# A change to a kernel

A Trainium2 kernel in raw Bass for eight cores. Each change is traced through the code before it is run; then its result is given, and at the end why.

## The inputs

From the reference program:

~~~python
kernel_name = 'mk_prb_d1_jaxref_1024_c98eac'
def setup_inputs(seed: int = 0):
    np.random.seed(seed)
    _w = jnp.asarray
    def _L0_attn_setup():
        import jax, jax.numpy as jnp
        import numpy as np
        DIM = 1024
        HEADS = 16
        DIM_HEAD = 64
        INNER = HEADS * DIM_HEAD
        SEQ = 4096
        BATCH = 1
        key = jax.random.key(seed)
        ks = jax.random.split(key, 6)
        s = 0.02
        return {'x': jax.random.normal(ks[0], (BATCH, SEQ, DIM), dtype=jnp.float32), 'Wq': jax.random.normal(ks[1], (DIM, INNER), dtype=jnp.float32) * s, 'Wk': jax.random.normal(ks[2], (DIM, INNER), dtype=jnp.float32) * s, 'Wv': jax.random.normal(ks[3], (DIM, INNER), dtype=jnp.float32) * s, 'Wo': jax.random.normal(ks[4], (INNER, DIM), dtype=jnp.float32) * s, 'bo': jax.random.normal(ks[5], (DIM,), dtype=jnp.float32) * s}
    _L0_attn_in = _L0_attn_setup()
    def _L0_ffn_setup():
        import jax, jax.numpy as jnp
        import numpy as np
        D_MODEL = 1024
        FFN = 1024
        N_EXPERTS = 8
        N_SHARED = 1
        TOP_K = 2
        B, S = (2, 2048)
        def _swiglu(h):
            a, b = jnp.split(h, 2, axis=-1)
            return jax.nn.silu(a) * b
        key = jax.random.key(seed)
        ks = jax.random.split(key, 12)
        sc = 0.02
        return {'x': jax.random.normal(ks[0], (B, S, D_MODEL), dtype=jnp.float32), 'gate_w': jax.random.normal(ks[1], (D_MODEL, N_EXPERTS), dtype=jnp.float32) * sc, 'gate_b': jnp.zeros((N_EXPERTS,), dtype=jnp.float32), 'sw1': jax.random.normal(ks[2], (N_SHARED, D_MODEL, 2 * FFN), dtype=jnp.float32) * sc, 'sb1': jnp.zeros((N_SHARED, 2 * FFN), dtype=jnp.float32), 'sw2': jax.random.normal(ks[3], (N_SHARED, FFN, D_MODEL), dtype=jnp.float32) * sc, 'sb2': jnp.zeros((N_SHARED, D_MODEL), dtype=jnp.float32), 'rw1': jax.random.normal(ks[4], (N_EXPERTS, D_MODEL, 2 * FFN), dtype=jnp.float32) * sc, 'rb1': jnp.zeros((N_EXPERTS, 2 * FFN), dtype=jnp.float32), 'rw2': jax.random.normal(ks[5], (N_EXPERTS, FFN, D_MODEL), dtype=jnp.float32) * sc, 'rb2': jnp.zeros((N_EXPERTS, D_MODEL), dtype=jnp.float32)}
    _L0_ffn_in = _L0_ffn_setup()
    _d = {
        "L0_attn_x": _L0_attn_in["x"],
        "L0_attn_Wq": _L0_attn_in["Wq"],
        "L0_attn_Wk": _L0_attn_in["Wk"],
        "L0_attn_Wv": _L0_attn_in["Wv"],
        "L0_attn_Wo": _L0_attn_in["Wo"],
        "L0_attn_bo": _L0_attn_in["bo"],
        "L0_ffn_gate_w": _L0_ffn_in["gate_w"],
        "L0_ffn_gate_b": _L0_ffn_in["gate_b"],
        "L0_ffn_sw1": _L0_ffn_in["sw1"],
        "L0_ffn_sb1": _L0_ffn_in["sb1"],
        "L0_ffn_sw2": _L0_ffn_in["sw2"],
        "L0_ffn_sb2": _L0_ffn_in["sb2"],
        "L0_ffn_rw1": _L0_ffn_in["rw1"],
        "L0_ffn_rb1": _L0_ffn_in["rb1"],
        "L0_ffn_rw2": _L0_ffn_in["rw2"],
        "L0_ffn_rb2": _L0_ffn_in["rb2"],
    }
    _x0 = _d["L0_attn_x"]
    _d["L0_attn_x"] = jax.random.normal(jax.random.fold_in(jax.random.key(seed), 1), (32, 2048, 1024), dtype=_x0.dtype)
    del _x0
    return _d
~~~

## The kernel

This version passes the check below. Parts that the changes do not touch are left out, as marked.

~~~python
from contextlib import ExitStack
import numpy as np
import ml_dtypes
import concourse.bass as bass
import concourse.mybir as mybir
from concourse.bass_utils import run_bass_kernel_spmd
import concourse.bass_utils as _bu
if not getattr(_bu, "_ldw_patched", False):
    _orig_run_command = _bu.run_command
    def _run_command_ldw(argv, **kw):
        argv = ["--enable-ldw-opt=true" if a == "--enable-ldw-opt=false" else a
                for a in argv]
        return _orig_run_command(argv, **kw)
    _bu.run_command = _run_command_ldw
    _bu._ldw_patched = True
F32 = mybir.dt.float32
BF16 = mybir.dt.bfloat16
I32 = mybir.dt.int32
AF = mybir.ActivationFunctionType
ALU = mybir.AluOpType
AX = mybir.AxisListType
N_CORES = 8
SEQ = 2048
D = 1024
NSEQ = 4
NT = SEQ // 128
EPS = 1e-5
BETA = 0.125
TOK = NSEQ * SEQ
BLK = 256
GRP = BLK // 128
HELD = 3
NBLK = 2 * TOK // BLK + 7
NQ = NBLK * BLK // 128
SPARE = 512
class Sig:
    def __init__(self, nc, ctx, name, table):
        self.sem = ctx.enter_context(nc.semaphore(name))
        self.n = 0
        self.table = table.setdefault(name, {})
    def mark(self, key, by=1):
        self.n += by
        self.table[key] = self.n
        return by
    def at(self, key):
        return self.table.get(key, 1)
def build_once(counts):
    n_seq = NSEQ
    nc = bass.Bass("TRN2", target_bir_lowering=False)
    x = nc.dram_tensor("x", [n_seq, SEQ, D], F32, kind="ExternalInput").ap()
    out = nc.dram_tensor("out", [TOK + SPARE, D], F32, kind="ExternalOutput").ap()
    wq = nc.dram_tensor("wq_pre", [8, 128, 8, 128], F32, kind="ExternalInput").ap()
    wk = nc.dram_tensor("wk_pre", [8, 128, 8, 128], F32, kind="ExternalInput").ap()
    wv = nc.dram_tensor("wv", [D, D], F32, kind="ExternalInput").ap()
    wo = nc.dram_tensor("wo", [D, D], F32, kind="ExternalInput").ap()
    bo = nc.dram_tensor("bo", [1, D], F32, kind="ExternalInput").ap()
    gw = nc.dram_tensor("gw_pre", [128, 8, 8], F32, kind="ExternalInput").ap()
    gb = nc.dram_tensor("gb", [1, 8], F32, kind="ExternalInput").ap()
    w1 = nc.dram_tensor("sw1_pre", [8, 128, 8, 2, 128], F32, kind="ExternalInput").ap()
    b1 = nc.dram_tensor("sb1_pre", [128, 16], F32, kind="ExternalInput").ap()
    w2 = nc.dram_tensor("sw2_pre", [8, 128, D], F32, kind="ExternalInput").ap()
    rw1 = nc.dram_tensor("rw1_pre", [1024, 16384], F32, kind="ExternalInput").ap()
    rb1 = nc.dram_tensor("rb1_pre", [1024, 16], F32, kind="ExternalInput").ap()
    rw2 = nc.dram_tensor("rw2_pre", [1024, 8192], F32, kind="ExternalInput").ap()
    rw1c = nc.dram_tensor("rw1_bf16", [1024, 16384], BF16).ap()
    rw2c = nc.dram_tensor("rw2_bf16", [1024, 8192], BF16).ap()
    xn_d = nc.dram_tensor("xn_rows", [TOK + SPARE, D], BF16).ap()
    slot_d = nc.dram_tensor("slot_rows", [128 * NQ, 2], I32).ap()
    rb2 = nc.dram_tensor("rb2", [8, D], F32, kind="ExternalInput").ap()
    sb2 = nc.dram_tensor("sb2", [1, D], F32, kind="ExternalInput").ap()
# ... lines 71 to 88 left out
    ident_h = nc.inline_tensor(np.eye(128, dtype=np.float32), name="identf")
# ... lines 90 to 92 left out
    with ctx:
        reserve = 212800
        nc.alloc_sbuf_tensor("manual_reserve", [128, reserve], mybir.dt.uint8)
        base = 16512
        off = [0]
        def sb(name, shape, dtype):
            nbytes = int(np.prod(shape[1:])) * (2 if dtype == BF16 else 4)
            o = (off[0] + 63) // 64 * 64
            t = nc.alloc_sbuf_tensor_at(name, shape, dtype, offset=base + o)
            off[0] = o + nbytes
            return t
        identf = sb("identf_sb", [128, 128], F32)
# ... lines 105 to 129 left out
        cw = sb("cw", [128, NT, 8], F32)
        cwT = sb("cwT", [10, SEQ], BF16)
# ... lines 132 to 138 left out
        AVT = sb("AVT", [128, 8, SEQ], BF16)
# ... lines 140 to 156 left out
        QT = sb("QT", [128, 2, SEQ], BF16)
        KT = sb("KT", [128, 2, SEQ], BF16)
# ... lines 159 to 209 left out
        pA = nc.alloc_psum_tensor("pA", [128, 2048], F32)
        pB = nc.alloc_psum_tensor("pB", [128, 2048], F32)
        def bank(i):
            return (pA if i < 4 else pB)[:, (i % 4) * 512:(i % 4) * 512 + 512]
        def pair(i):
            return (pA if i < 2 else pB)[:, (i % 2) * 1024:(i % 2) * 1024 + 1024]
        def sig(name):
            return Sig(nc, ctx, name, counts)
# ... lines 218 to 234 left out
        wq_in = [sig(f"wq_in{i}") for i in range(2)]
        wk_in = [sig(f"wk_in{i}") for i in range(2)]
# ... lines 237 to 249 left out
        cwT_ps = sig("cwT_ps")
# ... lines 251 to 259 left out
        v_sb = sig("v_sb")
# ... lines 261 to 271 left out
        top_dve = sig("top_dve")
# ... lines 273 to 275 left out
        cwT_done = sig("cwT_done")
        qk_sb = sig("qk_sb")
# ... lines 278 to 284 left out
        ry_sb = sig("ry_sb")
        slots = [(b, c) for b in range(4) for c in range(4 * b + 4)]
        block_end = [2 * (b + 1) * (b + 2) - 1 for b in range(4)]
        def skipped(i):
            b, c = slots[i]
            return max(0, c - 4 * b) * 128
        def diagonal(i):
            b, c = slots[i]
            return c >= 4 * b
        def back(hp, i, n):
            if i >= n:
                return hp, i - n
            return (hp - 1, i - n + 40) if hp > 0 else None
        def qk(k):
            return k % 2 == 0, slice((k // 2) * 512, (k // 2) * 512 + 512)
        def sync_prog(e):
            e.dma_start(out=identf[:, :], in_=ident_h.ap()).then_inc(first_in.sem, first_in.mark(0, 16))
            e.dma_start(out=gw_sb[:, :, :], in_=gw).then_inc(first_in.sem, first_in.mark("all", 16))
            def load_x(s, g):
                for i in range(4):
                    t, k = 4 * g + i, (g % 2) * 4 + i
                    e.dma_start(out=xr[:, k, :], in_=x[s, t * 128:(t + 1) * 128, :]).then_inc(
                        x_in[k].sem, x_in[k].mark((s, g), 16))
            def load_xo(s, t):
                k = t % 4
                e.dma_start(out=xo[:, k, :], in_=x[s, t * 128:(t + 1) * 128, :]).then_inc(
                    xo_in[k].sem, xo_in[k].mark((s, t), 16))
            load_x(0, 0)
            load_x(0, 1)
            e.dma_start(out=identb[:, :], in_=ident_bh.ap()).then_inc(const_in.sem, const_in.mark(1, 16))
            e.dma_start(out=below_sb[:, :], in_=below_h.ap()).then_inc(const_in.sem, const_in.mark(2, 16))
            e.dma_start(out=every_sb[:, :], in_=every_h.ap()).then_inc(const_in.sem, const_in.mark(3, 16))
            e.dma_start(out=tab_sb[:, :], in_=tab_h.ap()).then_inc(const_in.sem, const_in.mark(4, 16))
            e.dma_start(out=trimask[:, :], in_=tri_h.ap()).then_inc(const_in.sem, const_in.mark(5, 16))
            e.dma_start(out=gb_sb[:, :], in_=gb.rearrange("o e -> e o")).then_inc(const_in.sem, const_in.mark(9, 16))
            e.dma_start(out=payi[:, :, :, :], in_=token_h.ap().rearrange("p (a b c) -> p a b c", a=64, b=2)).then_inc(
                const_in.sem, const_in.mark(10, 16))
            e.dma_start(out=biasT[:, :], in_=b1).then_inc(const_in.sem, const_in.mark("all", 16))
            e.dma_start(out=slot_d, in_=spare_h.ap()).then_inc(spare_in.sem, spare_in.mark(0, 16))
            e.dma_start(out=xn_d[TOK:TOK + SPARE, :], in_=zero_h.ap()).then_inc(spare_in.sem, spare_in.mark("all", 16))
            for s in range(n_seq):
                if s > 0:
                    for k in range(4):
                        e.wait_ge(out_done[k].sem, out_done[k].at((s - 1, 12 + k)))
                    load_x(s, 1)
                for g in (2, 3):
                    e.wait_ge(xT_ps.sem, xT_ps.at((s, g - 2, 7)))
                    for i in range(4):
                        k = (g % 2) * 4 + i
                        e.wait_ge(xn_out[k].sem, xn_out[k].at((s, g - 2)))
                    load_x(s, g)
                e.wait_ge(s_done.sem, s_done.at((s, 7, 39)))
                if s + 1 < n_seq:
                    load_x(s + 1, 0)
                e.wait_ge(av_done.sem, av_done.at((s, 7, 39)))
                for t in range(4):
                    load_xo(s, t)
                for t in range(NT):
                    row = s * SEQ + t * 128
                    e.wait_ge(acc_y.sem, acc_y.at((s, t)))
                    e.dma_start(out=out[row:row + 128, :], in_=xo[:, t % 4, :]).then_inc(
                        out_done[t % 4].sem, out_done[t % 4].mark((s, t), 16))
                    if 2 <= t < NT - 2:
                        e.wait_ge(out_done[(t - 2) % 4].sem, out_done[(t - 2) % 4].at((s, t - 2)))
                        load_xo(s, t + 2)
        def pool_prog(e):
# ... lines 351 to 353 left out
            def load_qk(s, n):
                i = n % 2
                e.dma_start(out=wqb[:, i, :, :], in_=wq[n, :, :, :]).then_inc(wq_in[i].sem, wq_in[i].mark((s, n), 16))
                e.dma_start(out=wkb[:, i, :, :], in_=wk[n, :, :, :]).then_inc(wk_in[i].sem, wk_in[i].mark((s, n), 16))
            def load_w1(s, pr):
                i = pr % 2
                e.dma_start(out=w1b[:, i, :, :, :], in_=w1[pr, :, :, :, :]).then_inc(
                    w1_in[i].sem, w1_in[i].mark((s, pr), 16))
            def scatter(t):
                for k in range(2):
                    e.indirect_dma_start(
                        out=slot_d, out_offset=bass.IndirectOffsetOnAxis(ap=pos_i[:, k, t:t + 1], axis=0),
                        in_=payi[:, t, k, :], in_offset=None).then_inc(slot_out.sem, slot_out.mark((t, k), 16))
            mask = trimask[:, :]
            mask = bass.AP(mask.tensor, mask.offset, [list(mask.ap[0]), [0, 2], list(mask.ap[1])])
            def weights(s, hp):
                if hp == 0:
                    e.wait_ge(xnT_done.sem, xnT_done.at((s, 3, 7)))
                    e.wait_ge(gate_mm.sem, gate_mm.at((s, 3, 7)))
                    e.dma_start(out=wo_sb[:, :, :], in_=wo.rearrange("(c p) d -> p c d", p=128)).then_inc(
                        wo_in.sem, wo_in.mark(s, 16))
                if hp < 6:
                    e.wait_ge(p_done.sem, p_done.at((s, hp, 7)))
                    load_qk(s, hp + 2)
                elif hp == 7:
                    e.wait_ge(p_done.sem, p_done.at((s, 7, 7)))
                    load_w1(s, 0)
                    load_w1(s, 1)
                r0 = (s * 8 + hp) * 32
                e.dma_start(out=rw1c[r0:r0 + 32, :].rearrange("p (a b) -> p a b", b=2048),
                            in_=rw1[r0:r0 + 32, :].rearrange("p (a b) -> p a b", b=2048)).then_inc(
                    conv_in.sem, conv_in.mark((s, hp, 0), 16))
                e.dma_start(out=rw2c[r0:r0 + 32, :].rearrange("p (a b) -> p a b", b=2048),
                            in_=rw2[r0:r0 + 32, :].rearrange("p (a b) -> p a b", b=2048)).then_inc(
                    conv_in.sem, conv_in.mark((s, hp, 1), 16))
            for s in range(n_seq):
# ... lines 390 to 396 left out
                for g in range(4):
# ... lines 398 to 403 left out
                    if g == 0:
                        if s > 0:
                            e.wait_ge(y_done.sem, y_done.at((s - 1, NT - 1)))
                        e.memset(V_sb[:, :, :, 1, :], 1.0).then_inc(ones_set.sem, ones_set.mark(s))
                if s == 0:
                    e.wait_ge(const_in.sem, const_in.at("all"))
                for hp in range(8):
                    for i in range(40):
                        if diagonal(i):
                            o = skipped(i)
                            eb = expT[:, (40 * hp + i) % 8, :, o:o + 128]
                            e.wait_ge(exp_done.sem, exp_done.at((s, hp, i)))
                            e.tensor_tensor(eb, eb, mask, op=ALU.mult).then_inc(
                                mask_done.sem, mask_done.mark((s, hp, i)))
                        if i == 12:
                            weights(s, hp)
                        if last and (hp, i) == (2, 35):
                            e.wait_ge(spare_in.sem, spare_in.at("all"))
                            e.wait_ge(pay_done.sem, pay_done.at((s, 1)))
                            e.wait_ge(rank_dve.sem, rank_dve.at("pos"))
                        if last and hp > 2 and i in (13, 15, 17, 25, 27, 29, 31, 33):
                            scatter(8 * (hp - 3) + (i - 13) // 2 - (0 if i < 20 else 3))
                e.wait_ge(av_done.sem, av_done.at((s, 7, 39)))
                e.dma_start(out=w2b[:, :, :], in_=w2.rearrange("c p d -> p c d")).then_inc(
# ... lines 428 to 439 left out
            def load_w1(j):
                i = j % HELD
                e.indirect_dma_start(
                    out=rw1_sb[:, i, :], out_offset=None, in_=rw1c,
                    in_offset=bass.IndirectOffsetOnAxis(ap=wrow[:, j:j + 1], axis=0),
                    bounds_check=last_row, oob_is_err=False).then_inc(rw1_in[i].sem, rw1_in[i].mark((j, 0), 16))
                e.indirect_dma_start(
                    out=rb1_sb[:, i, :], out_offset=None, in_=rb1,
                    in_offset=bass.IndirectOffsetOnAxis(ap=wrow[:, j:j + 1], axis=0),
                    bounds_check=last_row, oob_is_err=False).then_inc(rw1_in[i].sem, rw1_in[i].mark(j, 16))
            def load_w2(j):
                i = j % HELD
                e.indirect_dma_start(
                    out=rw2_sb[i][:, :], out_offset=None, in_=rw2c,
                    in_offset=bass.IndirectOffsetOnAxis(ap=wrow[:, j:j + 1], axis=0),
                    bounds_check=last_row, oob_is_err=False).then_inc(rw2_in[i].sem, rw2_in[i].mark(j, 16))
            def load_x(j):
                i = j % 2
                for g in range(GRP):
                    e.indirect_dma_start(
                        out=xg[:, i, g, :], out_offset=None, in_=xn_d,
                        in_offset=bass.IndirectOffsetOnAxis(ap=sloti[:, GRP * j + g, 0:1], axis=0)).then_inc(
                        xg_in[i].sem, xg_in[i].mark((j, g), 16))
            def add_y(j):
                if j > 0:
                    e.wait_ge(ry_out.sem, 16 * GRP * j)
                for g in range(GRP):
                    e.wait_ge(ry_sb.sem, ry_sb.at((j, g)))
                    e.indirect_dma_start(
                        out=out, out_offset=bass.IndirectOffsetOnAxis(ap=sloti[:, GRP * j + g, 0:1], axis=0),
                        in_=ry[j % 2][:, g, :], in_offset=None, compute_op=ALU.add).then_inc(ry_out.sem, ry_out.mark((j, g), 16))
# ... lines 471 to 476 left out
            load_x(1)
            e.wait_ge(y_done.sem, y_done.at((n_seq - 1, NT - 1)))
            for j in range(1, HELD):
                load_w1(j)
# ... lines 481 to 501 left out
        def pe_prog(e):
            e.wait_ge(first_in.sem, first_in.at("all"))
            for s in range(n_seq):
                def turn_x(g, kc):
                    m = g * 8 + kc
                    if kc == 0:
                        e.wait_ge(xn_done.sem, xn_done.at((s, 4 * g + 3)))
                    if m >= 3:
                        e.wait_ge(xnf_done.sem, xnf_done.at((s, (m - 3) // 8, (m - 3) % 8)))
                    elif s > 0:
                        e.wait_ge(acc_y.sem, acc_y.at((s - 1, 12 + m // 2)))
                    for i in range(4):
                        mm = e.transpose(bank(m % 3)[:, i * 128:(i + 1) * 128],
                                         xr[:, (g % 2) * 4 + i, kc * 128:(kc + 1) * 128], identf[:, :])
                    mm.then_inc(xT_ps.sem, xT_ps.mark((s, g, kc)))
                def gate(g, kc):
                    e.wait_ge(xnf_done.sem, xnf_done.at((s, g, kc)))
                    if kc == 0 and g > 0:
                        e.wait_ge(glog_done.sem, glog_done.at((s, g - 1)))
                    e.matmul(bank(3)[0:8, :], gw_sb[:, kc, :], xnTf[:, kc, :], start=(kc == 0), stop=(kc == 7),
                             skip_group_check=True).then_inc(gate_mm.sem, gate_mm.mark((s, g, kc)))
                def turn_gate(g):
                    e.wait_ge(gsb_done.sem, gsb_done.at((s, g)))
                    for i in range(4):
                        mm = e.transpose(bank(3)[:, i * 8:i * 8 + 8], gsb[:, i * 128:(i + 1) * 128], identf[0:8, 0:8])
                    mm.then_inc(glT_ps.sem, glT_ps.mark((s, g)))
                def values(g, i):
                    t = 4 * g + i
                    if t == 0:
                        e.wait_ge(wv_in.sem, wv_in.at(s))
                    if t >= 2:
                        e.wait_ge(v_sb.sem, v_sb.at((s, t - 2)))
                    elif s > 0:
                        e.wait_ge(acc_y.sem, acc_y.at((s - 1, 14 + t)))
                    e.wait_ge(xnT_done.sem, xnT_done.at((s, g, 7)))
                    for kc in range(8):
                        for nb in range(2):
                            mm = e.matmul(pair(2 + t % 2)[:, nb * 512:(nb + 1) * 512],
                                          xnT[:, kc, t * 128:(t + 1) * 128],
                                          wv_sb[:, kc, nb * 512:(nb + 1) * 512],
                                          start=(kc == 0), stop=(kc == 7))
                    mm.then_inc(v_done.sem, v_done.mark((s, t)))
                for g in range(5):
                    for i in range(4):
# ... lines 546 to 555 left out
                        if g < 4 and i > 0:
                            gate(g, 2 * i)
                            gate(g, 2 * i + 1)
                def project(hp, k, kcs, to):
                    queries, tokens = qk(k)
                    w = wqb if queries else wkb
                    for kc in kcs:
                        mm = e.matmul(to, w[:, hp % 2, kc, :], xnT[:, kc, tokens], start=(kc == 0), stop=(kc == 7),
                                      skip_group_check=True)
                    if kcs[-1] == 7:
                        mm.then_inc(p_done.sem, p_done.mark((s, hp, k)))
                e.wait_ge(wq_in[0].sem, wq_in[0].at((s, 0)))
                e.wait_ge(wk_in[0].sem, wk_in[0].at((s, 0)))
                e.wait_ge(xnf_done.sem, xnf_done.at((s, 3, 7)))
                for k in range(8):
                    if k >= 3:
                        e.wait_ge(qk_sb.sem, qk_sb.at((s, 0, k - 3)))
                    project(0, k, range(8), bank(k % 3))
                def score(hp, i):
                    b, c = slots[i]
                    o = skipped(i)
                    sc = pair(i % 2)
                    if back(hp, i, 2) is not None:
                        e.wait_ge(exp_done.sem, exp_done.at((s,) + back(hp, i, 2)))
                    e.matmul(sc[:, o:512], KT[0:64, hp % 2, c * 128:(c + 1) * 128],
                             QT[0:64, hp % 2, b * 512 + o:(b + 1) * 512], start=True, stop=True, skip_group_check=True)
                    e.matmul(sc[:, 512 + o:1024], KT[64:128, hp % 2, c * 128:(c + 1) * 128],
                             QT[64:128, hp % 2, b * 512 + o:(b + 1) * 512], start=True, stop=True,
                             skip_group_check=True).then_inc(s_done.sem, s_done.mark((s, hp, i)))
                def av(hp, i):
                    b, c = slots[i]
                    o = skipped(i)
                    if c >= 4 * b:
                        e.wait_ge(mask_done.sem, mask_done.at((s, hp, i)))
                    else:
                        e.wait_ge(exp_done.sem, exp_done.at((s, hp, i)))
                    for hh in range(2):
                        u = 2 * (4 * hp + b) + hh
                        if c == 0 and u >= 3:
                            n, h = divmod(u - 3, 2)
                            e.wait_ge(avc_done.sem, avc_done.at((s, n // 4, n % 4, h)))
                        mm = e.matmul(bank(4 + u % 3)[:, o:512],
                                      V_sb[:, c, hp, hh:hh + 2, :].rearrange("p a d -> p (a d)"),
                                      expT[:, (40 * hp + i) % 8, hh, o:512], start=(c == 0), stop=(c == 4 * b + 3),
                                      skip_group_check=True)
                    mm.then_inc(av_done.sem, av_done.mark((s, hp, i)))
                e.wait_ge(v_sb.sem, v_sb.at((s, NT - 1)))
                e.wait_ge(glog_done.sem, glog_done.at((s, 3)))
                e.wait_ge(qk_sb.sem, qk_sb.at((s, 0, 7)))
                e.wait_ge(ones_set.sem, ones_set.at(s))
                for hp in range(8):
                    if hp < 7:
                        e.wait_ge(wq_in[(hp + 1) % 2].sem, wq_in[(hp + 1) % 2].at((s, hp + 1)))
                        e.wait_ge(wk_in[(hp + 1) % 2].sem, wk_in[(hp + 1) % 2].at((s, hp + 1)))
                    if hp > 0:
                        e.wait_ge(qk_sb.sem, qk_sb.at((s, hp, 7)))
                    for i in range(40):
                        score(hp, i)
                        ago = back(hp, i, 2)
                        if ago is not None:
                            if slots[ago[1]][1] == 1:
                                av(ago[0], ago[1] - 1)
                            if slots[ago[1]][1] > 0:
                                av(*ago)
                        if hp < 7 and i % 5 < 3:
                            k, r = divmod(i, 5)
                            if r == 0 and k > 0:
                                e.wait_ge(qk_sb.sem, qk_sb.at((s, hp + 1, k - 1)))
                            if s == n_seq - 1 and (hp, i) == (1, 20):
                                e.wait_ge(rank_dve.sem, rank_dve.at("within"))
                            if s == n_seq - 1 and (hp, i) == (1, 25):
                                e.wait_ge(rank_dve.sem, rank_dve.at("copied"))
                            project(hp + 1, k, range(3 * r, min(3 * r + 3, 8)), bank(7))
                        if s == n_seq - 1 and (hp, i) == (1, 19):
                            e.wait_ge(member_done.sem, member_done.at(0))
                            e.wait_ge(qk_sb.sem, qk_sb.at((s, 2, 3)))
                            e.matmul(bank(7), below_sb[:, :], member[:, :], start=True, stop=True,
                                     skip_group_check=True).then_inc(rank_ps.sem, rank_ps.mark("within"))
                        if s == n_seq - 1 and (hp, i) == (1, 24):
                            e.wait_ge(qk_sb.sem, qk_sb.at((s, 2, 4)))
                            e.matmul(bank(7), every_sb[:, :], member[:, :], start=True, stop=True,
                                     skip_group_check=True).then_inc(rank_ps.sem, rank_ps.mark("every"))
                av(7, 38)
                av(7, 39)
                for pr in range(8):
                    i = pr % 2
                    e.wait_ge(w1_in[i].sem, w1_in[i].at((s, pr)))
                    if pr > 0:
                        e.wait_ge(silu_done.sem, silu_done.at((s, pr - 1)))
                    else:
                        e.wait_ge(exp_done.sem, exp_done.at((s, 7, 39)))
                    for kc in range(8):
                        for nb in range(4):
                            mm = e.matmul(pA[:, nb * 512:(nb + 1) * 512], w1b[:, i, kc, 0, :],
                                          xnT[:, kc, nb * 512:(nb + 1) * 512], start=(kc == 0), stop=(kc == 7))
                    mm.then_inc(a_done.sem, a_done.mark((s, pr)))
                    if pr > 0:
                        e.wait_ge(g_done.sem, g_done.at((s, pr - 1)))
                    else:
                        e.wait_ge(avc_done.sem, avc_done.at((s, 7, 3, 1)))
                        e.wait_ge(top_dve.sem, top_dve.at((s, "cw")))
                        for t in range(NT):
                            mm = e.transpose(pB[0:8, t * 128:(t + 1) * 128], cw[:, t, :], identf[:, :])
                        mm.then_inc(cwT_ps.sem, cwT_ps.mark(s))
                        e.wait_ge(cwT_done.sem, cwT_done.at(s))
                    for kc in range(8):
                        for nb in range(4):
                            mm = e.matmul(pB[:, nb * 512:(nb + 1) * 512], w1b[:, i, kc, 1, :],
                                          xnT[:, kc, nb * 512:(nb + 1) * 512], start=(kc == 0), stop=(kc == 7))
                    mm.then_inc(b_done.sem, b_done.mark((s, pr)))
                e.wait_ge(silu_done.sem, silu_done.at((s, 7)))
                e.wait_ge(wo_in.sem, wo_in.at(s))
                e.wait_ge(avT_done.sem, avT_done.at((s, 7, 3)))
                e.wait_ge(bias_in.sem, bias_in.at("all"))
                for t in range(NT):
                    wp = pair(t % 4)
                    if t == 2:
# ... lines 673 to 688 left out
                    for nb in range(2):
                        mm = e.matmul(wp[:, nb * 512:(nb + 1) * 512], cwT[0:10, t * 128:(t + 1) * 128],
                                      rows_sb[0:10, nb * 512:(nb + 1) * 512], start=False, stop=True,
                                      skip_group_check=True)
                    mm.then_inc(y_done.sem, y_done.mark((s, t)))
            e.wait_ge(acc_y.sem, acc_y.at((n_seq - 1, NT - 1)))
            def turn(j):
                e.wait_ge(xg_in[j % 2].sem, xg_in[j % 2].at((j, GRP - 1)))
                for k in range(2):
# ... lines 698 to 702 left out
                    for i in range(4):
                        for g in range(GRP):
                            mm = e.transpose(to[:, i * BLK + g * 128:i * BLK + (g + 1) * 128],
                                             xg[:, j % 2, g, (4 * k + i) * 128:(4 * k + i + 1) * 128], identb[:, :])
                    mm.then_inc(xgT_ps.sem, xgT_ps.mark((j, k)))
            turn(0)
            for j in range(NBLK):
# ... lines 710 to 712 left out
                for pr in range(8):
# ... lines 714 to 717 left out
                    for kc in range(8):
                        c0 = kc * 2048 + pr * 128
                        mm = e.matmul(pA[:, ao:ao + BLK], rw1_sb[:, h, c0:c0 + 128], xgT[:, i, kc, :],
                                      start=(kc == 0), stop=(kc == 7))
                    mm.then_inc(ra_done.sem, ra_done.mark((j, pr)))
                    if n >= 2:
                        e.wait_ge(rg_done.sem, n - 1)
                    for kc in range(8):
                        c0 = kc * 2048 + 1024 + pr * 128
                        mm = e.matmul(pA[:, 1024 + ao:1024 + ao + BLK], rw1_sb[:, h, c0:c0 + 128], xgT[:, i, kc, :],
                                      start=(kc == 0), stop=(kc == 7))
                    mm.then_inc(rb_mm.sem, rb_mm.mark((j, pr)))
                if j + 1 < NBLK:
                    turn(j + 1)
                e.wait_ge(rw2_in[h].sem, rw2_in[h].at(j))
                e.wait_ge(rg_done.sem, rg_done.at((j, 7)))
                for g in range(GRP):
                    if j > 0:
                        e.wait_ge(ry_sb.sem, ry_sb.at((j - 1, g)))
                    for fc in range(8):
                        for nb in range(2):
                            mm = e.matmul(pair(2 + g)[:, nb * 512:(nb + 1) * 512],
                                          rgT[:, i, fc, g * 128:(g + 1) * 128],
                                          rw2_sb[h][:, fc * 1024 + nb * 512:fc * 1024 + (nb + 1) * 512],
                                          start=(fc == 0), stop=(fc == 7))
                    mm.then_inc(ry_done.sem, ry_done.mark((j, g)))
        def act_prog(e):
            def scale(s, g):
                e.wait_ge(stat_done.sem, stat_done.at((s, 4 * g + 3)))
                e.activation(lnv[:, :], mv[:, 4 * g:4 * g + 4, 1], AF.Ln, bias=epsc[:, :]).then_inc(
                    ln_done.sem, ln_done.mark((s, g)))
                e.wait_ge(ln_done.sem, ln_done.at((s, g)))
                e.activation(rstd[:, 4 * g:4 * g + 4], lnv[:, :], AF.Exp, scale=-0.5).then_inc(
                    rstd_done.sem, rstd_done.mark((s, g)))
# ... lines 752 to 815 left out
        def bc16(ap2d):
            return bass.AP(ap2d.tensor, ap2d.offset, [list(d) for d in ap2d.ap] + [[0, 8]])
        def ranks(e):
            def step(key):
                return rank_dve.sem, rank_dve.mark(key)
            def steady():
                e.wait_ge(rank_dve.sem, rank_dve.n)
# ... lines 823 to 835 left out
            def over_last(ap, n):
                return bass.AP(ap.tensor, ap.offset, [list(d) for d in ap.ap] + [[0, n]])
            def over_first(ap, n):
                d = [list(x) for x in ap.ap]
                return bass.AP(ap.tensor, ap.offset, [d[0], [0, n]] + d[1:])
            f1v = first[:, :, :].rearrange("p t x -> p x t")
            f2v = second[:, :, :].rearrange("p t x -> p x t")
            e.wait_ge(rank_ps.sem, rank_ps.at("within"))
            e.tensor_copy(rank[:, 2, :], bank(7)).then_inc(*step("within"))
            yield
            e.wait_ge(rank_ps.sem, rank_ps.at("every"))
            e.tensor_copy(rank[:, 0, :], bank(7)).then_inc(*step("copied"))
            yield
            steady()
# ... lines 850 to 892 left out
            steady()
            e.tensor_scalar(block_e, block_e, 7.0, 128.0, op0=ALU.min, op1=ALU.mult).then_inc(*step("w2"))
            steady()
            e.tensor_tensor(same[:, HELD:NBLK], block_e[:, HELD:NBLK], block_e[:, 0:NBLK - HELD],
# ... lines 897 to 903 left out
        def dve_prog(e):
# ... lines 905 to 908 left out
            e.memset(epsc[:, :], EPS).then_inc(dve_set.sem, dve_set.mark("eps"))
            e.memset(cwT[:, :], 1.0).then_inc(dve_set.sem, dve_set.mark("cwT"))
            def stats(s, t):
                g, i = divmod(t, 4)
                k = (g % 2) * 4 + i
                e.wait_ge(x_in[k].sem, x_in[k].at((s, g)))
                e.bn_stats(bn[:, i, 0, :], xr[:, k, 0:512]).then_inc(bn_done.sem, bn_done.mark((s, t, 0)))
                e.bn_stats(bn[:, i, 1, :], xr[:, k, 512:1024]).then_inc(bn_done.sem, bn_done.mark((s, t, 1)))
                e.wait_ge(bn_done.sem, bn_done.n)
                e.bn_aggr(mv[:, t, :], bn[:, i, :, :]).then_inc(stat_done.sem, stat_done.mark((s, t)))
            def normed(s, t):
                g, i = divmod(t, 4)
                k = (g % 2) * 4 + i
                e.wait_ge(rstd_done.sem, rstd_done.at((s, g)))
                e.tensor_scalar(xr[:, k, :], xr[:, k, :], mv[:, t, 0:1], rstd[:, t:t + 1],
                                op0=ALU.subtract, op1=ALU.mult).then_inc(xn_done.sem, xn_done.mark((s, t)))
# ... lines 925 to 928 left out
            for s in range(n_seq):
                def logits(g):
                    e.wait_ge(glT_ps.sem, glT_ps.at((s, g)))
                    e.tensor_copy(glog[:, 4 * g:4 * g + 4, :],
                                  bank(3)[:, 0:32].rearrange("p (a x) -> p a x", a=4)).then_inc(
                        glog_done.sem, glog_done.mark((s, g)))
                for g in range(4):
                    for kc in range(8):
# ... lines 937 to 939 left out
                        if g > 0:
                            e.wait_ge(gate_mm.sem, gate_mm.at((s, g - 1, kc)))
                            e.wait_ge(xnT_done.sem, xnT_done.at((s, g - 1, kc)))
                        e.tensor_copy(xnTf[:, kc, :], bank((g * 8 + kc) % 3)).then_inc(
                            xnf_done.sem, xnf_done.mark((s, g, kc)))
                        if g < 3:
# ... lines 946 to 959 left out
                    if (s, g) == (0, 0):
                        e.wait_ge(const_in.sem, const_in.at("all"))
                    e.tensor_scalar(gsb[:, :], bank(3)[0:8, :], gb_sb[:, :], None, op0=ALU.add).then_inc(
                        gsb_done.sem, gsb_done.mark((s, g)))
                logits(3)
                def evacuate(hp, k, frm):
                    queries, tokens = qk(k)
                    e.wait_ge(p_done.sem, p_done.at((s, hp, k)))
                    if queries:
                        e.tensor_scalar(QT[:, hp % 2, tokens], frm, BETA, None, op0=ALU.mult).then_inc(
                            qk_sb.sem, qk_sb.mark((s, hp, k)))
                    else:
                        e.tensor_copy(KT[:, hp % 2, tokens], frm).then_inc(qk_sb.sem, qk_sb.mark((s, hp, k)))
                for k in range(4):
                    e.wait_ge(xn_out[k].sem, xn_out[k].at((s, 2)))
                for k in range(8):
                    evacuate(0, k, bank(k % 3))
                g3 = glog[:, :, :]
                e.wait_ge(glog_done.sem, glog_done.n)
                e.reduce_max(mx3, g3, axis=AX.X, negate=True).then_inc(top_dve.sem, top_dve.mark((s, "max")))
                e.wait_ge(top_dve.sem, top_dve.n)
                e.tensor_tensor(probs, g3, bc16(mxa), op=ALU.add).then_inc(top_dve.sem, top_dve.mark((s, "shift")))
                def first_of_max(srcv, fdst, w):
# ... lines 983 to 1003 left out
                def choose():
# ... lines 1005 to 1011 left out
                    e.wait_ge(top_dve.sem, top_dve.n)
                    e.tensor_copy(first[:, s * NT:(s + 1) * NT, :], f1).then_inc(top_dve.sem, top_dve.mark((s, "f1")))
                    if s == 0:
                        e.wait_ge(const_in.sem, const_in.at("all"))
                    e.tensor_copy(payf[:, s * NT:(s + 1) * NT, 0, 1], mxa).then_inc(pay_done.sem, pay_done.mark((s, 0)))
                    yield
                    e.tensor_scalar(c1, f1, -2.0, None, op0=ALU.mult).then_inc(top_dve.sem, top_dve.mark((s, "m0")))
# ... lines 1019 to 1022 left out
                    e.wait_ge(top_dve.sem, top_dve.n)
                    e.tensor_copy(second[:, s * NT:(s + 1) * NT, :], c2).then_inc(top_dve.sem, top_dve.mark((s, "f2")))
                    e.tensor_copy(payf[:, s * NT:(s + 1) * NT, 1, 1], mxa).then_inc(pay_done.sem, pay_done.mark((s, 1)))
                    e.tensor_tensor(f1, f1, c2, op=ALU.add).then_inc(top_dve.sem, top_dve.mark((s, "both")))
                    e.wait_ge(top_dve.sem, top_dve.n)
                    e.tensor_tensor(cw[:, :, :], probs, f1, op=ALU.mult).then_inc(top_dve.sem, top_dve.mark((s, "cw")))
                    yield
                choice = choose()
                ranking = ranks(e)
                def norm(hp, b, part):
                    n = 4 * hp + b
                    bank0, bank1 = bank(4 + 2 * n % 3), bank(4 + (2 * n + 1) % 3)
                    if part == 0:
                        e.wait_ge(av_done.sem, av_done.at((s, hp, block_end[b])))
                        if avT_done.n:
                            e.wait_ge(avT_done.sem, avT_done.n)
                        e.transpose(sums[0:64, :], bank0[64:128, :]).then_inc(norm_dve.sem, norm_dve.mark((s, n, "t0")))
                        e.tensor_copy(avS[0:64, :], bank0[0:64, :]).then_inc(avc_done.sem, avc_done.mark((s, hp, b, 0)))
                    elif part == 1:
                        e.transpose(sums[64:128, :], bank1[0:64, :]).then_inc(
                            norm_dve.sem, norm_dve.mark((s, n, "t1")))
                        e.tensor_copy(avS[64:128, :], bank1[64:128, :]).then_inc(
                            avc_done.sem, avc_done.mark((s, hp, b, 1)))
                    else:
                        e.wait_ge(norm_dve.sem, norm_dve.n)
                        e.reciprocal(r16[:, :], sums[:, :].rearrange("p (i c) -> p i c", c=32)[:, :, 0]).then_inc(
                            norm_dve.sem, norm_dve.mark((s, n, "r")))
                        e.wait_ge(norm_dve.sem, norm_dve.n)
                        spread = bass.AP(r16[:, :].tensor, r16[:, :].offset, [list(d) for d in r16[:, :].ap] + [[0, 32]])
                        e.transpose(rcp[:, :].rearrange("p (i c) -> p i c", c=32), spread).then_inc(
                            norm_dve.sem, norm_dve.mark((s, n, "tr")))
                        e.wait_ge(norm_dve.sem, norm_dve.n)
                        e.wait_ge(avc_done.sem, avc_done.n)
                        e.tensor_tensor(AVT[:, hp, b * 512:(b + 1) * 512], avS[:, :], rcp[:, :], op=ALU.mult).then_inc(
                            avT_done.sem, avT_done.mark((s, hp, b)))
                for hp in range(8):
                    for i in range(40):
                        if hp < 7 and i % 5 == 3:
                            evacuate(hp + 1, i // 5, bank(7))
                        for part in range(3):
                            ago = back(hp, i, 2 + part)
                            if ago is not None and ago[1] in block_end:
                                norm(ago[0], block_end.index(ago[1]), part)
                        if hp == 0 and i in (19, 29):
                            next(choice)
                        if s == n_seq - 1 and (hp, i) == (0, 34):
                            e.wait_ge(top_dve.sem, top_dve.at((n_seq - 1, "f2")))
                            e.tensor_tensor(member[:, :].rearrange("p (x t) -> p x t", t=64), first[:, :, :].rearrange("p t x -> p x t"),
                                            second[:, :, :].rearrange("p t x -> p x t"), op=ALU.add).then_inc(
                                member_done.sem, member_done.mark(0))
                        if s == n_seq - 1 and (hp, i) in ((1, 19), (1, 24), (1, 29), (1, 34), (2, 19), (2, 29)):
                            next(ranking)
                for part in range(3):
                    norm(7, 3, part)
                e.wait_ge(cwT_ps.sem, cwT_ps.at(s))
                e.tensor_copy(cwT[0:8, :], pB[0:8, :]).then_inc(cwT_done.sem, cwT_done.mark(s))
                for pr in range(8):
                    e.wait_ge(b_done.sem, b_done.at((s, pr)))
                    e.wait_ge(silu_done.sem, silu_done.at((s, pr)))
                    e.scalar_tensor_tensor(gT[:, pr, :], pB[:, 0:2048], biasT[:, pr + 8:pr + 9],
                                           sa[:, :], op0=ALU.add, op1=ALU.mult).then_inc(
                        g_done.sem, g_done.mark((s, pr)))
                    if pr == 3 and s + 1 < n_seq:
                        for t in range(4):
                            stats(s + 1, t)
# ... lines 1088 to 1095 left out
            def turned(j):
                for k in range(2):
                    e.wait_ge(xgT_ps.sem, xgT_ps.at((j, k)))
                    if j > 1 and k == 0:
                        e.wait_ge(rb_mm.sem, rb_mm.at((j - 2, 7)))
                    e.tensor_copy(xgT[:, j % 2, 4 * k:4 * k + 4, :],
                                  pA[:, k * 1024:k * 1024 + 512].bitcast(BF16).rearrange("p (a b) -> p a b", b=BLK)).then_inc(
                        xgT_done.sem, xgT_done.mark((j, k)))
# ... lines 1104 to 1124 left out
def build_program():
    counts = {}
    build_once(counts)
    return build_once(counts)
_PROG_CACHE = {}
def _get_prog(n_seq=NSEQ):
    if n_seq not in _PROG_CACHE:
        _PROG_CACHE[n_seq] = build_program()
    return _PROG_CACHE[n_seq]
# ... lines 1134 to 1171 left out
def kernel(**inputs):
    x = np.ascontiguousarray(inputs["L0_attn_x"], np.float32)
    w = _prep_weights(inputs)
    nc = _get_prog(NSEQ)
    in_maps = []
    for c in range(N_CORES):
        m = dict(w)
        m["x"] = np.ascontiguousarray(x[c * NSEQ:(c + 1) * NSEQ])
        in_maps.append(m)
    res = run_bass_kernel_spmd(nc, in_maps, core_ids=list(range(N_CORES)))
    outs = [res.results[c]["out"][:TOK].reshape(NSEQ, SEQ, D) for c in range(N_CORES)]
    return np.concatenate(outs, axis=0)
~~~

## The check

Each version is built for the chip and then run in the instruction-level simulator with its race detector on. The run must end, and the outputs must be finite and agree with the reference within bounds. A version can fail by a data race, a semaphore race, a deadlock, NaN or inf, wrong values, a read of memory that it has not written, or a refusal by the build. The simulator fills memory that was never written with NaN and refuses most reads of bytes that still belong to an earlier tile. The race detector takes semaphore waits and drains, with what follows from them, as order. Queue order serves between TensorE's matmuls and transposes, except in the row-tile case below; on another engine it does not order a compute instruction's write after an earlier compute instruction's read, whatever the distance. It also counts as data races, when nothing orders them, two engines on one PSUM bank and 32-partition quadrant, reads included; two matmuls from different row tiles of one tiling mode into one bank and quadrant; and two Pool instructions in which different Q7 cores both read or both write the same 16 partitions, the cores being counted from each operand's start partition. A wait on an engine's compute instruction covers its earlier compute instructions. Most reads of SBUF or PSUM bytes last written under another tensor's name are refused, padding included.

## Change 1, to the kernel above

~~~diff
--- before.py
+++ after.py
@@ -295,6 +295,8 @@
             if i >= n:
                 return hp, i - n
             return (hp - 1, i - n + 40) if hp > 0 else None
+        def due(hp, i):
+            return divmod(8 * hp + 4 + i // 5, 8)
         def qk(k):
             return k % 2 == 0, slice((k // 2) * 512, (k // 2) * 512 + 512)
         def sync_prog(e):
@@ -415,7 +417,7 @@
                             e.wait_ge(exp_done.sem, exp_done.at((s, hp, i)))
                             e.tensor_tensor(eb, eb, mask, op=ALU.mult).then_inc(
                                 mask_done.sem, mask_done.mark((s, hp, i)))
-                        if i == 12:
+                        if i == 24:
                             weights(s, hp)
                         if last and (hp, i) == (2, 35):
                             e.wait_ge(spare_in.sem, spare_in.at("all"))
@@ -567,10 +569,10 @@
                 e.wait_ge(wq_in[0].sem, wq_in[0].at((s, 0)))
                 e.wait_ge(wk_in[0].sem, wk_in[0].at((s, 0)))
                 e.wait_ge(xnf_done.sem, xnf_done.at((s, 3, 7)))
-                for k in range(8):
-                    if k >= 3:
-                        e.wait_ge(qk_sb.sem, qk_sb.at((s, 0, k - 3)))
-                    project(0, k, range(8), bank(k % 3))
+                for k in range(4):
+                    if k == 3:
+                        e.wait_ge(v_sb.sem, v_sb.at((s, NT - 2)))
+                    project(0, k, range(8), bank(k if k < 3 else 4))
                 def score(hp, i):
                     b, c = slots[i]
                     o = skipped(i)
@@ -601,15 +603,12 @@
                     mm.then_inc(av_done.sem, av_done.mark((s, hp, i)))
                 e.wait_ge(v_sb.sem, v_sb.at((s, NT - 1)))
                 e.wait_ge(glog_done.sem, glog_done.at((s, 3)))
-                e.wait_ge(qk_sb.sem, qk_sb.at((s, 0, 7)))
+                e.wait_ge(qk_sb.sem, qk_sb.at((s, 0, 2)))
                 e.wait_ge(ones_set.sem, ones_set.at(s))
                 for hp in range(8):
-                    if hp < 7:
-                        e.wait_ge(wq_in[(hp + 1) % 2].sem, wq_in[(hp + 1) % 2].at((s, hp + 1)))
-                        e.wait_ge(wk_in[(hp + 1) % 2].sem, wk_in[(hp + 1) % 2].at((s, hp + 1)))
-                    if hp > 0:
-                        e.wait_ge(qk_sb.sem, qk_sb.at((s, hp, 7)))
                     for i in range(40):
+                        if slots[i][1] == 0 and (hp, i) != (0, 0):
+                            e.wait_ge(qk_sb.sem, qk_sb.at((s, hp, 2 * slots[i][0] + 1)))
                         score(hp, i)
                         ago = back(hp, i, 2)
                         if ago is not None:
@@ -617,22 +616,36 @@
                                 av(ago[0], ago[1] - 1)
                             if slots[ago[1]][1] > 0:
                                 av(*ago)
-                        if hp < 7 and i % 5 < 3:
-                            k, r = divmod(i, 5)
-                            if r == 0 and k > 0:
-                                e.wait_ge(qk_sb.sem, qk_sb.at((s, hp + 1, k - 1)))
+                        ph, k = due(hp, i)
+                        if ph < 8 and i % 5 < 3:
+                            r = i % 5
+                            if r == 0:
+                                e.wait_ge(qk_sb.sem, qk_sb.at((s, ph, k - 1) if k else (s, ph - 1, 7)))
+                                if k == 0:
+                                    e.wait_ge(wq_in[ph % 2].sem, wq_in[ph % 2].at((s, ph)))
+                                    e.wait_ge(wk_in[ph % 2].sem, wk_in[ph % 2].at((s, ph)))
                             if s == n_seq - 1 and (hp, i) == (1, 20):
                                 e.wait_ge(rank_dve.sem, rank_dve.at("within"))
                             if s == n_seq - 1 and (hp, i) == (1, 25):
                                 e.wait_ge(rank_dve.sem, rank_dve.at("copied"))
-                            project(hp + 1, k, range(3 * r, min(3 * r + 3, 8)), bank(7))
+                            project(ph, k, range(3 * r, min(3 * r + 3, 8)), bank(7))
+                        if hp == 7 and i in (29, 31, 33, 35):
+                            q = (i - 29) // 2
+                            e.wait_ge(top_dve.sem, top_dve.at((s, "cw")))
+                            if q > 0:
+                                e.wait_ge(cwT_done.sem, cwT_done.at((s, q - 1)))
+                            else:
+                                e.wait_ge(qk_sb.sem, qk_sb.at((s, 7, 7)))
+                            for t in range(4 * q, 4 * q + 4):
+                                mm = e.transpose(bank(7)[0:8, (t % 4) * 128:(t % 4 + 1) * 128], cw[:, t, :], identf[:, :])
+                            mm.then_inc(cwT_ps.sem, cwT_ps.mark((s, q)))
                         if s == n_seq - 1 and (hp, i) == (1, 19):
                             e.wait_ge(member_done.sem, member_done.at(0))
-                            e.wait_ge(qk_sb.sem, qk_sb.at((s, 2, 3)))
+                            e.wait_ge(qk_sb.sem, qk_sb.at((s, 1, 7)))
                             e.matmul(bank(7), below_sb[:, :], member[:, :], start=True, stop=True,
                                      skip_group_check=True).then_inc(rank_ps.sem, rank_ps.mark("within"))
                         if s == n_seq - 1 and (hp, i) == (1, 24):
-                            e.wait_ge(qk_sb.sem, qk_sb.at((s, 2, 4)))
+                            e.wait_ge(qk_sb.sem, qk_sb.at((s, 2, 0)))
                             e.matmul(bank(7), every_sb[:, :], member[:, :], start=True, stop=True,
                                      skip_group_check=True).then_inc(rank_ps.sem, rank_ps.mark("every"))
                 av(7, 38)
@@ -653,11 +666,7 @@
                         e.wait_ge(g_done.sem, g_done.at((s, pr - 1)))
                     else:
                         e.wait_ge(avc_done.sem, avc_done.at((s, 7, 3, 1)))
-                        e.wait_ge(top_dve.sem, top_dve.at((s, "cw")))
-                        for t in range(NT):
-                            mm = e.transpose(pB[0:8, t * 128:(t + 1) * 128], cw[:, t, :], identf[:, :])
-                        mm.then_inc(cwT_ps.sem, cwT_ps.mark(s))
-                        e.wait_ge(cwT_done.sem, cwT_done.at(s))
+                        e.wait_ge(cwT_done.sem, cwT_done.at((s, 3)))
                     for kc in range(8):
                         for nb in range(4):
                             mm = e.matmul(pB[:, nb * 512:(nb + 1) * 512], w1b[:, i, kc, 1, :],
@@ -972,8 +981,8 @@
                         e.tensor_copy(KT[:, hp % 2, tokens], frm).then_inc(qk_sb.sem, qk_sb.mark((s, hp, k)))
                 for k in range(4):
                     e.wait_ge(xn_out[k].sem, xn_out[k].at((s, 2)))
-                for k in range(8):
-                    evacuate(0, k, bank(k % 3))
+                for k in range(4):
+                    evacuate(0, k, bank(k if k < 3 else 4))
                 g3 = glog[:, :, :]
                 e.wait_ge(glog_done.sem, glog_done.n)
                 e.reduce_max(mx3, g3, axis=AX.X, negate=True).then_inc(top_dve.sem, top_dve.mark((s, "max")))
@@ -1057,12 +1066,17 @@
                             avT_done.sem, avT_done.mark((s, hp, b)))
                 for hp in range(8):
                     for i in range(40):
-                        if hp < 7 and i % 5 == 3:
-                            evacuate(hp + 1, i // 5, bank(7))
+                        if i % 5 == 3 and due(hp, i)[0] < 8:
+                            evacuate(*due(hp, i), bank(7))
                         for part in range(3):
                             ago = back(hp, i, 2 + part)
                             if ago is not None and ago[1] in block_end:
                                 norm(ago[0], block_end.index(ago[1]), part)
+                        if hp == 7 and i in (30, 32, 34, 36):
+                            q = (i - 30) // 2
+                            e.wait_ge(cwT_ps.sem, cwT_ps.at((s, q)))
+                            e.tensor_copy(cwT[0:8, q * 512:(q + 1) * 512], bank(7)[0:8, :]).then_inc(
+                                cwT_done.sem, cwT_done.mark((s, q)))
                         if hp == 0 and i in (19, 29):
                             next(choice)
                         if s == n_seq - 1 and (hp, i) == (0, 34):
@@ -1074,8 +1088,6 @@
                             next(ranking)
                 for part in range(3):
                     norm(7, 3, part)
-                e.wait_ge(cwT_ps.sem, cwT_ps.at(s))
-                e.tensor_copy(cwT[0:8, :], pB[0:8, :]).then_inc(cwT_done.sem, cwT_done.mark(s))
                 for pr in range(8):
                     e.wait_ge(b_done.sem, b_done.at((s, pr)))
                     e.wait_ge(silu_done.sem, silu_done.at((s, pr)))
~~~

### Trace

1. The hunks, in order:
- `due(hp, i)`: new helper, `divmod(8*hp + 4 + i//5, 8)`.
- Pool: `weights(s, hp)` moves from i = 12 to i = 24. It touches wqb, wkb, w1b, wo_sb and the conversion DMAs.
- PE prologue: four projections instead of eight, into banks 0, 1, 2 and 4. The wait on `qk_sb (0, k-3)` goes and a wait on `v_sb (s, NT-2)` comes.
- PE before the head loop: `qk_sb (s,0,7)` becomes `(s,0,2)`. Waits per head pair go, and a wait on `qk_sb` comes at each c == 0.
- PE in the loop: project by `due`, the wq/wk waits at k == 0, four cw transpose groups in bank 7 at hp 7, and new keys for the rank matmuls.
- PE in the shared FFN: 16 transposes into pB go; the wait is `cwT_done (s,3)`.
- DVE: four early evacuations, the rest by `due`, four cwT copies at hp 7, and the single pB copy removed.

2. `due` by hand. (0,0) gives 4, so (0,4). (0,5) gives (0,5), (0,15) gives (0,7), (0,20) gives (1,0), (0,35) gives (1,3). (1,0) gives (1,4). (7,15) gives (7,7), and (7,20) gives (8,0), which both engines exclude by `ph < 8` and `due(hp, i)[0] < 8`. Heads 0..7 each get k = 0..7 once, with 0..3 of head 0 in the prologue. PE projects at i%5 = 0, 1, 2 and DVE evacuates at i%5 == 3 with the same i//5, so the pairs match. The pieces `range(3*r, min(3*r+3, 8))` cover kc 0..7.

3. Are Q and K ready for each score? Slots with c == 0 are i = 0, 4, 12, 24, with b = 0, 1, 2, 3. Block b reads Q block b (k = 2b) and K blocks 0..b (up to k = 2b+1). The wait is `qk_sb.at((s, hp, 2 * slots[i][0] + 1))`, which is exact. For (0,0) the prior wait on `(s,0,2)` covers k = 0 and 1. Head 0 block 2 starts at i = 12; k = 5 is projected at i = 5..7 and evacuated at DVE i = 8. Block 3 starts at 24; k = 7 is evacuated at 18. Head 1 block 1 starts at (1,4); its k = 3 is evacuated at (0,38). Every producer stands earlier in both programs.

4. Prologue banks. k = 0..2 go to banks 0..2, covered by `xnf_done (s,3,7)` as the last reads of the turned x. k = 3 goes to bank 4. Values use `pair(2 + t % 2)`, so t = 14 holds banks 4-5 and t = 15 holds banks 6-7. The wait `v_sb.at((s, NT - 2))` releases banks 4-5, and a copy of t = 15 touches other banks. The V copy itself lies in a left-out part.
Scores use banks 0-3: banks 0..2 are free by `qk_sb (s,0,2)`, and bank 3 by `glog_done (s,3)`.

5. Does AV overwrite bank 4 before DVE has read k = 3? The pre-loop wait reaches only k = 2, and the c == 0 wait for k = 3 stands at i = 4. The first AV is issued at i = 3: `back(0,3,2)` is (0,1), with c == 1, so av(0,0) writes bank 4 there. That would race by these two waits alone.
At i = 0, however, `due` gives (0,4) with r = 0, and `e.wait_ge(qk_sb.sem, qk_sb.at((s, ph, k - 1) ...))` waits for (s,0,3). It precedes i = 3 on the PE, so bank 4 has been read.

6. Bank 7. Its first use is (0,0), after `v_sb (s, NT-1)`. Each later k waits for the evacuation of k-1, and k = 0 waits for (ph-1, 7). Rank matmul at (1,19): the previous holder is (1,7), evacuated at DVE 18, and the wait is `qk_sb (s,1,7)`. DVE copies "within" at 19, and PE waits for it at 20 before (2,0). At (1,24) the holder is (2,0), evacuated at 23; the wait is `qk_sb (s,2,0)`. PE waits "copied" at 25 before (2,1). All uses are separated.

7. Weight buffers. `load_qk(s, hp + 2)` overwrites index hp%2 after `p_done (s,hp,7)`, now signalled at PE (hp,17). Its last projection reads wk, and the Q projections precede it; the Trainium skill (TensorE) states that matmuls complete in program order, so both buffers are free. Head 2 is loaded at Pool (0,24) and awaited at PE (1,20). Head 1 is awaited at (0,20); its load falls in left-out Pool lines, as `weights` supplies 2..7 only. Head 0 is awaited in the prologue. `wq_in[i]` gets its next increment only after the p_done that follows the previous wait, so no wait can be met by two loads.
If `weights` still stood at i = 12, Pool would sit waiting for PE 17; at 24 it has already issued the masks of 20..23, and PE needs none later to reach 17. For hp 7, `load_w1` waits for `p_done (s,7,7)`, which is later than before and still covers the weight reads.

8. QT and KT reuse. Evacuating (hp+1, k) writes index (hp+1)%2, last read by the scores of hp-1. DVE first waits for p_done, which PE signals after those scores. For k = 4..7 of hp the last readers are the scores of hp-2, covered the same way. Sync's `load_x(s+1, 0)` still waits for `s_done (s,7,39)`, behind PE's wait on `qk_sb (s,7,7)`; any sharing of that space stays ordered. The wait on `xn_out[k]` for (s,2) still precedes the first evacuation.

9. Cycles between PE and DVE? PE (hp,0) needs the evacuation at DVE (hp-1,28), behind norm parts of slot 23 at 25..27, whose AV PE issues at 25. PE (hp,5) needs DVE 3, behind the norm of (hp-1,39) at 1 and 2, whose AV PE issues at (hp,1). PE (hp,12) needs DVE 8, behind the norm of slot 3 at 5..7, issued by PE at 5. PE 24 needs DVE 18, behind the norm of slot 11 at 13..15. In each case the producer is earlier. The `choose` step at (0,19) follows evacuations up to 18, so block 3's wait at PE 24 does not depend on it; (1,0)'s evacuation at DVE 23 does, as head 1's evacuations after that step did before. What `choose` waits on is partly left out.

10. The cw transposes. At (7,29) PE waits "cw" and `qk_sb (s,7,7)`; bank 7 was last read at DVE (7,18). Four transposes write `[0:8, 0:512]`, fp32 in and out. DVE at 30 waits `cwT_ps (s,0)` and copies to cwT columns 0..511. PE 31 waits `cwT_done (s,0)`, and so on to q = 3 at PE 35 and DVE 36. AV stays on banks 4..6. There is no accumulation, so cleared written bits in bank 7 harm nothing. Columns 0..2047 are all written.

11. The end of a sequence. PE waits `cwT_done (s,3)` before the second FFN half writes pB, so bank 7 is free, with banks 4-6 still released by the kept `avc_done (s,7,3,1)`. The same wait orders cwT's rows 0..7 and the earlier memset of rows 8-9 before the `cwT[0:10, ...]` reads. Over the next sequence, DVE's rewriting of cwT follows a `cwT_ps` wait, after PE's former reads; rewriting cw follows `cwT_ps (s,3)`.
Removing the old DVE copy drops only a wait for transposes that are gone. Sig counts rise in program order: p_done and qk_sb by k, cwT_ps and cwT_done by four per sequence. No printed line uses the old key `s` for the cwT signals.

12. No buffer is added and no operand changes its memory kind. The riskiest access is the reuse of bank 4 by av(0,0) after projection k = 3; the r = 0 wait at (0,0) on `qk_sb (s,0,3)` closes it. What remains uncertain is the left-out ACT order and the left-out Pool waits at a sequence's start. The forecast is a pass.

Verdict before the run: it passes the check (chance of passing: 90 in 100).

### Result

The version passed the check. It also gave the right result on a Trainium2 chip.

## Why change 1 passed

A near version failed with a data race:

~~~text
PsumBankConflict: PSUM bank conflict (core 0): DVE READ(pA) and the earlier PE WRITE(pA) both use PSUM bank 0, partitions 0-31, and nothing orders them: the earlier instruction is PE instruction #465 and engine DVE is only synchronized with PE instructions through #464.
Prior Instruction I-684 :  PE Matmult out=[dt.float32@pA_set:[[2048, 128], [1, 512]]] in=[dt.bfloat16@QT_79_set:[[4096, 64], [1, 512]], dt.bfloat16@KT_80_set:[[4096, 64], [1, 128]]] start_tensor_calc=True stop_tensor_calc=True tile_size=(64, 128) tile_position=(0, 0) 
[cut]
~~~

From that version to this one:

~~~diff
--- before.py
+++ after.py
@@ -571,7 +571,7 @@
                 e.wait_ge(xnf_done.sem, xnf_done.at((s, 3, 7)))
                 for k in range(4):
-                    if k >= 3:
-                        e.wait_ge(qk_sb.sem, qk_sb.at((s, 0, k - 3)))
-                    project(0, k, range(8), bank(k % 3))
+                    if k == 3:
+                        e.wait_ge(v_sb.sem, v_sb.at((s, NT - 2)))
+                    project(0, k, range(8), bank(k if k < 3 else 4))
                 def score(hp, i):
                     b, c = slots[i]
@@ -604,8 +604,9 @@
                 e.wait_ge(v_sb.sem, v_sb.at((s, NT - 1)))
                 e.wait_ge(glog_done.sem, glog_done.at((s, 3)))
+                e.wait_ge(qk_sb.sem, qk_sb.at((s, 0, 2)))
                 e.wait_ge(ones_set.sem, ones_set.at(s))
                 for hp in range(8):
                     for i in range(40):
-                        if slots[i][1] == 0:
+                        if slots[i][1] == 0 and (hp, i) != (0, 0):
                             e.wait_ge(qk_sb.sem, qk_sb.at((s, hp, 2 * slots[i][0] + 1)))
                         score(hp, i)
@@ -982,5 +983,5 @@
                     e.wait_ge(xn_out[k].sem, xn_out[k].at((s, 2)))
                 for k in range(4):
-                    evacuate(0, k, bank(k % 3))
+                    evacuate(0, k, bank(k if k < 3 else 4))
                 g3 = glog[:, :, :]
                 e.wait_ge(glog_done.sem, glog_done.n)
~~~

The place where it could most easily have broken is the handover of banks 0 and 1 from the projections to the first scores. `score(0, 0)` writes `pair(0)`, which is banks 0 and 1. The rule that decides it comes from the check and the PSUM page: two engines may not touch one bank and quadrant unordered.

In the near version `bank(k % 3)` put projection k = 3 in bank 0. Before `score(0, 0)` the PE waited only for `qk_sb` of (s, 0, 1). The wait that covers k = 3 comes with the r = 0 projection, which stands after that score. So DVE's copy of k = 3 out of bank 0 met a score matmul that nothing held back.

The message fits. PE #465 has QT and KT operands on 64 partitions, 512 output columns and tile position (0, 0), which is the first score matmul, and DVE is synchronized only through #464. The matmul just before that score is the last one of projection k = 3, so it is #464; its `p_done` is what the evacuation of k = 3 waits for, and DVE reads bank 0 under no other wait that reaches #464 and stops there. The read is therefore that evacuation.

Here k = 3 goes to `bank(k if k < 3 else 4)`, after `v_sb.at((s, NT - 2))` has released bank 4. The wait `qk_sb.at((s, 0, 2))` then covers the reads of banks 0 to 2. The r = 0 wait at (0, 0) covers k = 3 before `av(0, 0)` writes bank 4 at i = 3.

The trace in hindsight. The forecast was right. Steps 4 and 5 decided it: step 4 frees banks 0 to 2 for the scores by `qk_sb (s,0,2)`, the handover at which the near version failed, and step 5 finds the wait that protects bank 4. Step 4 rested on the left-out V copy, step 7 on the left-out load of head 1's weights, and step 9 on partly left-out waits in `choose`. The pass settles those doubts for the simulator, and the chip gave the right result in its run.

To carry over. When early projections are moved among PSUM banks that the scores use next, check for each bank that its last evacuation is awaited before the first score or AV matmul into it; a wait on a lower-numbered projection does not cover a later one in the same bank.
